# A change to a kernel

A Trainium2 kernel in raw Bass. Each change is traced through the code before it is run; then its result is given, and at the end why.

## The inputs

From the reference program:

~~~python
kernel_name = 'mk_metaformer_d1_conv_nchw128_r4_4e395d'
_drawn_inputs = setup_inputs
def setup_inputs(seed: int=0):
    np.random.seed(seed)
    _w = jnp.asarray
    def _rec_inputs():
        import jax
        import jax.numpy as jnp
        _gk = jax.random.key(seed)
        x = -7.109e-05 + 0.9999 * jax.random.normal(jax.random.fold_in(_gk, 1), (8, 32, 64, 64), jnp.float32)
        return x
    x = _rec_inputs()
    def _L0_conv_setup():
        import jax, jax.numpy as jnp
        import numpy as np
        HEADS = 4
        WS = 8
        EPS = 1e-06
        key = jax.random.key(seed)
        k1, k2, k3 = jax.random.split(key, 3)
        B, C, H, W = (8, 32, 64, 64)
        x = jax.random.normal(k1, (B, C, H, W), dtype=jnp.float32)
        norm_w = jnp.ones((C,), dtype=jnp.float32)
        norm_b = jnp.zeros((C,), dtype=jnp.float32)
        qkv_w = jax.random.normal(k2, (3 * C, C), dtype=jnp.float32) * C ** (-0.5)
        qkv_b = jnp.zeros((3 * C,), dtype=jnp.float32)
        proj_w = jax.random.normal(k3, (C, C), dtype=jnp.float32) * C ** (-0.5)
        proj_b = jnp.zeros((C,), dtype=jnp.float32)
        return {'x': x, 'norm_w': norm_w, 'norm_b': norm_b, 'qkv_w': qkv_w, 'qkv_b': qkv_b, 'proj_w': proj_w, 'proj_b': proj_b}
    _L0_conv_all = _L0_conv_setup()
    _L0_conv_in = {k: v for k, v in _L0_conv_all.items() if k in ('norm_w', 'norm_b', 'qkv_w', 'qkv_b', 'proj_w', 'proj_b')}
    del _L0_conv_all
    def _L0_ffn_setup():
        import jax, jax.numpy as jnp
        import numpy as np
        B, N, D, C, E, K = (8, 2048, 32, 32, 8, 2)
        key = jax.random.key(seed)
        k0, k1, k2 = jax.random.split(key, 3)
        x = jax.random.normal(k0, (B, N, D), dtype=jnp.float32)
        router_w = jax.random.normal(k1, (D, E), dtype=jnp.float32) * 0.05
        router_b = jnp.zeros((E,), dtype=jnp.float32)
        expert_w = jax.random.normal(k2, (E, D, C), dtype=jnp.float32) * (1.0 / np.sqrt(D))
        expert_b = jnp.zeros((E, C), dtype=jnp.float32)
        return {'x': x, 'router_w': router_w, 'router_b': router_b, 'expert_w': expert_w, 'expert_b': expert_b}
    _L0_ffn_all = _L0_ffn_setup()
    _L0_ffn_in = {k: v for k, v in _L0_ffn_all.items() if k in ('router_w', 'router_b', 'expert_w', 'expert_b')}
    del _L0_ffn_all
    return {'x': x, 'L0_conv_norm_w': _L0_conv_in['norm_w'], 'L0_conv_norm_b': _L0_conv_in['norm_b'], 'L0_conv_qkv_w': _L0_conv_in['qkv_w'], 'L0_conv_qkv_b': _L0_conv_in['qkv_b'], 'L0_conv_proj_w': _L0_conv_in['proj_w'], 'L0_conv_proj_b': _L0_conv_in['proj_b'], 'L0_ffn_router_w': _L0_ffn_in['router_w'], 'L0_ffn_router_b': _L0_ffn_in['router_b'], 'L0_ffn_expert_w': _L0_ffn_in['expert_w'], 'L0_ffn_expert_b': _L0_ffn_in['expert_b']}
def setup_inputs(seed=0):
    import zlib
    import numpy as np
    out = dict(_drawn_inputs(seed))
    spreads = {'L0_conv_norm_w': (1.0, 0.2),
     'L0_conv_norm_b': (0.0, 0.1),
     'L0_conv_qkv_b': (0.0, 0.1),
     'L0_conv_proj_b': (0.0, 0.1),
     'L0_ffn_router_b': (0.0, 0.1),
     'L0_ffn_expert_b': (0.0, 0.1)}
    factors = {}
    for name, (base, spread) in spreads.items():
        noise = np.random.default_rng([zlib.crc32(name.encode()), seed]).standard_normal(out[name].shape)
        drawn = base * np.exp(spread * noise) if base else spread * noise
        out[name] = jnp.asarray(drawn.astype(out[name].dtype))
    for name, factor in factors.items():
        out[name] = (out[name] * factor).astype(out[name].dtype)
    return out
~~~

## The kernel

This version passes the check below. Parts that the changes do not touch are left out, as marked.

~~~python
from contextlib import ExitStack
import concourse.bass as bass
from concourse import mybir
B, C, H, W = 8, 32, 64, 64
HEADS, WS, E = 4, 8, 8
D = C // HEADS
TOK = WS * WS
NW = W // WS
P = 128
IMG = P // C
GROUPS = B // IMG
CHUNK = WS * W
BANDS = H // WS
CHUNKS = GROUPS * BANDS
QUAD = 4
QUADS = CHUNKS // QUAD
PAIRS = IMG // 2
HALVES = HEADS // 2
SPLITS, SLOTS = 3, 4
# ... lines 20 to 33 left out
def metaformer_block(nc, io):
    x_v = io["x"].rearrange("(g b) c y x -> g (b c) (y x)", b=IMG)
    out_v = io["out"].rearrange("(g b) c (n y) x -> (b c) g n (y x)", b=IMG, y=WS)
    with ExitStack() as ctx:
        def sb(name, shape, dt=F32):
            return ctx.enter_context(nc.sbuf_tensor(name, shape, dt))
        def sem(name):
            return ctx.enter_context(nc.semaphore(name))
# ... lines 42 to 47 left out
        x_rep = stage[:, :].rearrange("p (s b n) -> p s b n", s=SLOTS, b=IMG)
        centred = x_win
# ... lines 50 to 53 left out
        v_cols = sb("v_cols", [P, 2, NW * IMG * HALVES, 2, 2, D])
        v_flat = v_cols[:].rearrange("p u g b n d -> p (u g b n d)")
# ... lines 56 to 62 stand in the diff
        mean_flat = sb("mean_flat", [P, PIECES * (C + 1)])
        mean_pieces = [mean_flat[:, r * C:r * C + C] for r in range(PIECES)]
# ... lines 65 to 77 left out
        gate_copy = [q_sb, k_sb]
# ... lines 79 to 87 left out
        const, at = {}, 0
# ... lines 89 to 106 left out
        psum = ctx.enter_context(nc.psum_tensor("psum", [P, 8, 512], F32))
        bank = [psum[:, i, :] for i in range(8)]
        SHARED, OUT_BANK, TURN_BANKS = 0, 1, (6, 7)
        score_banks = psum[:, 2:6, :]
        x_loaded = [sem(f"x_loaded{q}") for q in range(QUADS)]
# ... lines 112 to 121 left out
        ln1, ln2 = norm_sems("ln1"), norm_sems("ln2")
# ... lines 123 to 141 left out
        score_ps = sem("score_ps")
        max_done = sem("max_done")
        shifted_done = sem("shifted_done")
# ... lines 145 to 147 left out
        o_turned = sem("o_turned")
# ... lines 149 to 151 left out
        proj_ps = sem("proj_ps")
        proj_kept = sem("proj_kept")
# ... lines 154 to 160 stand in the diff
        rep_ps = sem("rep_ps")
        rep_done = sem("rep_done")
# ... lines 163 to 166 left out
        gate_ps = sem("gate_ps")
        scaled_done = sem("scaled_done")
        gate_copied = sem("gate_copied")
        pool_scaled = sem("pool_scaled")
        y_step = sem("y_step")
        summed = sem("summed")
# ... lines 173 to 182 stand in the diff
        def wide(k):
            return small[:, k, :].unsqueeze(2).to_broadcast([P, CHUNK // E, E])
        def g(t):
            return t.rearrange("p (g e) -> p g e", e=E)
        class Gates:
            def __init__(self, quad):
                at = [x_win[:, (quad * QUAD + k) * CHUNK:(quad * QUAD + k + 1) * CHUNK] for k in range(QUAD)]
                self.logit, self.b = at[0], at[0]
# ... lines 191 to 205 stand in the diff
        def _(sp):
            per = BANDS // QUAD
            start = CHUNK
            sp.dma_start(stage[:, 0:start], x_v[0, :, 0:start]).then_inc(x_start_loaded, 16)
            for q in range(QUADS):
                skip = start if q == 0 else 0
                sp.dma_start(stage[:, q * QUAD * CHUNK + skip:(q + 1) * QUAD * CHUNK],
# ... lines 213 to 219 stand in the diff
                                 gate_parts[32 * j:32 * j + 32, :, :]).then_inc(gates_in[j], 16)
            def repeat_tokens(c):
# ... lines 222 to 238 stand in the diff
                    repeat_tokens(c + 3)
                if c % QUAD == 2 and c // QUAD + 1 < QUADS:
                    move_gates(c // QUAD + 1)
                sp.wait_ge(summed, c + 1)
                sp.dma_start(out_v[:, c // BANDS, c % BANDS, :], out_sb[:, c % 2, :]).then_inc(stored[c % 2], 16)
            for u in range(2):
                sp.wait_ge(stored[u], CHUNKS // 2 * 16)
        @block.gpsimd
        def _(pool):
# ... lines 248 to 264 left out
            def divide(n, hf):
                pool.wait_ge(o_recip, n * 2 + (hf + 1))
                t = o_tok[:, hf, :, :]
                for p in range(PAIRS):
                    last = pool.tensor_tensor(
# ... lines 270 to 272 left out
                        .to_broadcast([P, 8, 2, D]), ALU.mult)
                last.then_inc(o_normed, 1)
            def residual(n):
                pool.wait_ge(proj_kept, n + 1 + X2)
                at = slice(n * CHUNK, n * CHUNK + CHUNK)
                pool.tensor_tensor(act_all[:, at], proj_sb[:, :], x_win[:, at], ALU.add).then_inc(x2_done, 1)
# ... lines 279 to 282 left out
                pool.wait_ge(first_half, firsts[0])
            def equal(out, a, b):
# ... lines 285 to 291 stand in the diff
                elif n in (6, 14):
                    one = pool.tensor_tensor(g(w.b), g(w.a), rank8, ALU.mult)
                elif n == 8:
                    one = equal(g(w.mask1), g(w.b), wide(best_rank))
                elif n == 9:
                    follow(pool.tensor_scalar(w.rest, w.mask1, FAR, None, ALU.mult))
                    one = pool.tensor_tensor(w.rest, w.rest, w.logit_t, ALU.add)
                elif n == 11:
                    one = pool.tensor_tensor(small[:, near, :], small[:, second, :], small[:, best, :], ALU.subtract)
                elif n == 12:
                    one = pool.tensor_tensor(small[:, gap, :], small[:, near, :], small[:, rden, :], ALU.mult)
                elif n == 13:
                    one = equal(g(w.a), g(w.rest), wide(second))
                elif n == 16:
                    one = equal(g(w.mask2), g(w.b), wide(second_rank))
                elif n == 21:
                    one = pool.tensor_tensor(g(w.a), g(w.mask1), wide(p_best), ALU.mult)
                elif n == 22:
                    one = pool.tensor_tensor(g(w.b), g(w.mask2), wide(p_second), ALU.mult)
                elif n == 23:
# ... lines 312 to 324 stand in the diff
                    if 0 <= k < 4:
                        for n in EARLY_STEPS[k][part]:
                            gates(quad, n)
            divide(0, 0)
            for m in range(1, CHUNKS):
                early(m, 0)
                divide(m - 1, 1)
                early(m, 1)
                divide(m, 0)
                residual(m - 1)
            divide(CHUNKS - 1, 1)
# ... lines 336 to 352 stand in the diff
                        early(CHUNKS, 1)
# ... lines 354 to 360 stand in the diff
        def centre(pe, sems, quad, j, source, half=None, banks=(0, 1)):
            c = quad * QUAD + j
            if half != 1:
                pe.wait_ge(sems["squared"], c + (1 + XC - len(banks)))
            one = nc.tensor.matmul(bank[banks[j % len(banks)]][:, cols(half)], const["c_centre"][:, :], source(c, half),
                                   start=True, stop=True)
            if half != 0:
                one.then_inc(sems["centred_ps"], 1)
        def variances(pe, sems, quad, at=2):
            pe.wait_ge(sems["std_ready"], quad + ONE)
            pe.wait_ge(sems["squared"], quad * QUAD + (QUAD + XC))
# ... lines 372 to 376 left out
        CENTRE_BANKS, VAR_BANK = (0, 1, 2), 7
        def first_squares(quad, j):
            return (squares if quad % 2 == 0 else probs)[:, j, :]
        def piece_variances(pe, quad):
            pe.wait_ge(ln1["std_ready"], quad + ONE)
            pe.wait_ge(ln1["squared"], quad * QUAD + (QUAD + XC))
# ... lines 383 to 387 left out
            last.then_inc(ln1["var_ps"], 1)
        def piece_spread(pe, quad):
            pe.wait_ge(ln1["rstd_ready"], quad + (1 + ONE))
            pe.wait_ge(ln1["normed"], quad * QUAD + NORMED)
            for r in range(PIECES):
                for j in range(QUAD):
# ... lines 394 to 396 left out
                    if r == PIECES - 1:
                        one.then_inc(ln1["rstd_ps"], 1)
        def square(act, sems, quad, j, target, banks=(0, 1)):
            c = quad * QUAD + j
            centred = bank[banks[j % len(banks)]]
            act.wait_ge(sems["centred_ps"], c + 1)
            nc.scalar.activation(target[:, bass.ds(c * CHUNK, CHUNK)], centred[:, :], ACT.Copy)
            if j == 0:
                act.wait_ge(sems["var_ps"], quad + ONE)
            nc.scalar.activation(squares[:, j, :], centred[:, :], ACT.Square).then_inc(sems["squared"], 1)
        def first_square(act, quad, j):
            c = quad * QUAD + j
            bank_at = bank[CENTRE_BANKS[c % 3]]
            act.wait_ge(ln1["centred_ps"], c + 1)
            nc.scalar.activation(act_all[:, bass.ds(c * CHUNK, CHUNK)], bank_at[:, :], ACT.Copy)
            if j == 0 and quad >= 2:
                act.wait_ge(ln1["var_ps"], quad - 1 + ONE)
            nc.scalar.activation(first_squares(quad, j), bank_at[:, :], ACT.Square).then_inc(ln1["squared"], 1)
        def deviations(act, sems, quad, eps, at=VAR_BANK):
            act.wait_ge(sems["var_ps"], quad + (1 + ONE))
            act.wait_ge(sems["rstd_ready"], quad + ONE)
            nc.scalar.activation(std[:, 0:PIECE], bank[at][:, 0:PIECE], ACT.Sqrt, bias=eps
                                 ).then_inc(sems["std_ready"], 1)
        def normalise(dve, sems, quad, j, target, banks):
            c = quad * QUAD + j
            at = bass.ds(c * CHUNK, CHUNK)
            dve.wait_ge(sems["rstd_ps"], c + (1 + ONE))
            nc.vector.tensor_tensor(target[:, at], target[:, at], bank[banks[j % len(banks)]][:, :],
                                    ALU.mult).then_inc(sems["normed"], 1)
        @block.tensor
        def _(pe):
# ... lines 428 to 440 left out
            def first_centre(quad, js):
                for j in js:
# ... lines 443 to 447 left out
                    if c >= 3:
                        pe.wait_ge(ln1["squared"], c - 2 + XC)
                    nc.tensor.matmul(bank[CENTRE_BANKS[c % 3]][:, :], const["c_centre"][:, :], natural(c, None),
                                     start=True, stop=True).then_inc(ln1["centred_ps"], 1)
# ... lines 452 to 463 left out
            def queries(m):
                pe.wait_ge(x_cur_ready, m + 1)
                pe.wait_ge(proj_kept, m + 1)
                nc.tensor.matmul(bank[0][:, :], const["c_wq"][:, :], x_cur[:, :],
                                 start=True, stop=True).then_inc(q_ps, 1)
# ... lines 469 to 472 left out
            def values(m):
                pe.wait_ge(k_done, m + 1)
                after_early(m - 1)
                for w in range(NW):
                    for hl in range(2):
                        last = nc.tensor.matmul(bank[SHARED][64 * hl:64 * hl + 64, w * 64:w * 64 + 64],
                                                x_cur[:, w * TOK:w * TOK + TOK], const["c_wv"][:, hl, :],
                                                start=True, stop=True)
                last.then_inc(v_ps, 1)
            def scores(m, u, hf):
# ... lines 483 to 485 left out
                pe.wait_ge(shifted_done, m * 4 + hf * 2)
# ... lines 487 to 494 left out
                last.then_inc(score_ps, 1)
            def turn(n, v):
                if v % 2 == 0:
                    pe.wait_ge(shifted_done, n * 4 + (v // 2 + 1))
# ... lines 499 to 505 left out
            def weigh(n, u, v):
# ... lines 507 to 509 left out
                if v % 4 == 0:
                    pe.wait_ge(o_turned, n * 2 + hf)
# ... lines 512 to 522 left out
            def project(n, at=SHARED):
                pe.wait_ge(o_back, n * 2 + 2)
                nc.tensor.matmul(bank[at][:, :], const["c_wp"][:, :], o_chan[:, :],
                                 start=True, stop=True).then_inc(proj_ps, 1)
            def tokens(c, half):
                at = cols(half)
                return act_all[:, bass.ds(c * CHUNK + at.start, at.stop - at.start)]
            def chunk(m, u, first=False, final=False):
                before = (m - 1, 1 - u)
                for hf in range(2):
# ... lines 533 to 535 left out
                        at, back = before, NW
                    behind = not (first and hf == 0)
# ... lines 538 to 552 stand in the diff
                        weigh(*at, back - 2)
# ... lines 554 to 559 stand in the diff
                        pe.wait_ge(regroup_ready, 2)
                        nc.tensor.matmul(bank[SHARED][:, 0:2 * P], regroup[:, :], sel_sum[:, :], start=True, stop=True)
                        nc.tensor.matmul(bank[SHARED][:, 2 * P:2 * P + 2 * C], const["c_centre"][:, :],
# ... lines 563 to 569 left out
            def router(quad, at=SHARED):
                pe.wait_ge(ln2["squared"], quad * QUAD + (QUAD + XC))
                for j in range(QUAD):
                    cols_at = (quad * QUAD + j) * CHUNK
                    last = nc.tensor.matmul(bank[at][32 * j:32 * j + 32, :], const["c_router"][:, 0, 0:C],
                                            centred[:, cols_at:cols_at + CHUNK], start=True, stop=True)
                last.then_inc(logits_ps, 1)
            def early_norm(m):
                quad, k = (m - 2) // 6, (m - 2) % 6
                if 0 <= quad < EARLY:
                    pe.wait_ge(k_done, m + 2)
                    if k < QUAD:
                        pe.wait_ge(x2_done, quad * QUAD + k + 1 + X2)
# ... lines 583 to 587 left out
            def after_early(m):
                quad, k = (m - 2) // 6, (m - 2) % 6
                if 0 <= quad < EARLY:
                    if k < QUAD:
                        pe.wait_ge(ln2["squared"], quad * QUAD + k + 1 + XC)
                    elif k == QUAD:
                        pe.wait_ge(ln2["std_ready"], quad + 1 + ONE)
# ... lines 595 to 609 left out
            def replicate(c, first_bank):
                for b in range(2):
                    rows = slice(32 * b, 32 * b + 32)
                    last = nc.tensor.matmul(bank[first_bank + b][:, :], centre_rep[rows, :],
                                            act_all[rows, c * CHUNK:c * CHUNK + CHUNK], start=True, stop=True)
                last.then_inc(rep_ps, 1)
            def gate_pair(c, eh, pair):
                if pair == 0:
                    wait_past(pe, gate_copied, c * 2 + eh)
                    wait_past(pe, scaled_done, c * 4 + (2 * eh - 1))
                else:
                    wait_past(pe, scaled_done, c * 4 + 2 * eh)
# ... lines 622 to 626 left out
                last.then_inc(gate_ps, 1)
            def experts(c, eh):
                pe.wait_ge(scaled_done, c * 4 + (2 * eh + 2))
                pe.wait_ge(pool_scaled, c * 2 + (eh + 1))
                for b in range(IMG):
                    last = nc.tensor.matmul(bank[6 + c % 2][32 * b:32 * b + 32, :], we_centred[:, eh, :],
                                            scaled[eh][:, b, :], start=False, stop=(eh == 1),
                                            skip_group_check=True)
# ... lines 635 to 658 stand in the diff
                    else:
                        variances(pe, ln2, quad, at=0)
                        router(quad, at=1)
            turn(CHUNKS - 1, NW - 2)
# ... lines 663 to 677 stand in the diff
                        pe.wait_ge(gates_in[c % QUAD], c // QUAD * 16 + 16)
                    gate_pair(c, eh, 0)
                    gate_pair(c, eh, 1)
# ... lines 681 to 686 stand in the diff
                        bias(c)
            experts(CHUNKS - 1, 1)
        @block.scalar
        def _(act):
            for sems in (ln1, ln2):
                act.sem_inc(sems["squared"], XC)
                act.sem_inc(sems["std_ready"], ONE)
            act.sem_inc(exp_done, EXP)
            act.sem_inc(proj_kept, X2)
# ... lines 696 to 701 left out
            nc.scalar.activation(std[:, 0:3], const["c_eps"][:, :], ACT.Sqrt)
            for quad in range(QUADS):
# ... lines 704 to 715 left out
            def copy_queries(m, u):
                act.wait_ge(q_ps, m + 1)
                nc.scalar.activation(q_two[:, u, :], bank[0][:, :], ACT.Identity, bias=qb_scaled[:, 0:1],
                                     scale=SCALE).then_inc(q_done, 1)
# ... lines 720 to 724 left out
            def mask_keys(m, u, h):
                if h == 0:
                    act.wait_ge(k_done, m + 1)
                one = nc.scalar.activation(k_head[:, u, h, :], k_sb[:, :], ACT.Copy,
# ... lines 729 to 731 left out
            def copy_values(m, u):
                act.wait_ge(v_ps, m + 1)
                for hl in range(2):
                    nc.scalar.activation(v_cols[64 * hl:64 * hl + 64, u, :, hl, 0, :],
                                         bank[SHARED][64 * hl:64 * hl + 64, :].rearrange("p (g d) -> p g d", d=D),
                                         ACT.Copy).then_inc(v_done, 1)
            def exps(n, w):
                act.wait_ge(turned_ps, n * NW + (w + 1 + TURNED))
                nc.scalar.activation(probs[:, w % 4, :], bank[TURN_BANKS[w % 2]][:, :], ACT.Exp).then_inc(exp_done, 1)
            def keep_projection(n):
                act.wait_ge(proj_ps, n + 1 + ONE)
                act.wait_ge(x2_done, n + X2)
                nc.scalar.activation(proj_sb[:, :], bank[SHARED][:, :], ACT.Identity, bias=proj_bias[:, 0:1]
# ... lines 745 to 770 stand in the diff
                    if k < QUAD:
                        square(act, ln2, quad, k, centred, banks=(SHARED,))
# ... lines 773 to 776 left out
            def early_gates(m, hf):
                for quad in range(EARLY):
                    k = m - (6 * quad + 8)
                    if (k, hf) == (1, 1):
                        gate_exps(quad)
# ... lines 782 to 788 stand in the diff
                    behind = not (first and hf == 0)
                    if hf == 0 and not final:
# ... lines 791 to 804 stand in the diff
                    if hf == 0 and not final:
                        mask_keys(m + 1, 1 - u, 0)
                    elif not final:
                        mask_keys(m + 1, 1 - u, 3)
                    exps(m, 4 * hf + 1)
                    if hf == 1 and not first:
# ... lines 811 to 813 left out
                    if hf == 0 and not final:
# ... lines 815 to 819 left out
            deviations(act, ln1, QUADS - 1, const["c_eps"][:, 0:1])
            act.wait_ge(x_win_ready, CHUNKS)
            copy_queries(0, 0)
# ... lines 823 to 826 left out
            copy_values(0, 0)
            instance_deviation(1)
            chunk(0, 0, first=True)
            for m in range(1, CHUNKS):
                chunk(m, m % 2, final=(m == CHUNKS - 1))
            def copy_gates(c, eh):
                act.wait_ge(gate_ps, c * 4 + (2 * eh + 1))
# ... lines 834 to 855 stand in the diff
                        if n == 0:
                            gate_exps(due)
                        else:
                            gate_copies(due, n)
                    if (c, eh) == (0, 0):
                        early_gates(CHUNKS, 1)
                    if (c, eh) == (0, 1):
                        early_gates(CHUNKS + 1, 0)
# ... lines 864 to 878 stand in the diff
                dve.wait_ge(ln1["normed"], c + (1 + NORMED))
                nc.vector.bn_stats(stats[:, bass.ds(c, 1), :].rearrange("p a s -> p (a s)"),
# ... lines 881 to 885 left out
            def instance_affine(g):
# ... lines 887 to 889 left out
                nc.vector.tensor_scalar(inst[:, 2, g:g + 1], inst[:, 1, g:g + 1], const["c_nw"][:, 0:1], None,
                                        ALU.mult).then_inc(inst_step, 1)
                dve.wait_ge(inst_step, g * 4 + 3)
                nc.vector.tensor_tensor(inst[:, 3, g:g + 1], moments[:, g, 0:1], inst[:, 2, g:g + 1],
                                        ALU.mult).then_inc(inst_step, 1)
# ... lines 895 to 897 left out
                nc.vector.tensor_scalar(inst_t[:, at], inst[:, 3, g:g + 1].to_broadcast([P, BANDS]),
                                        -1.0, const["c_nb"][:, 0:1], ALU.mult, ALU.add).then_inc(affine_ready, 1)
# ... lines 900 to 902 left out
            def reciprocals_first(quad):
                dve.wait_ge(ln1["std_ready"], quad + (1 + ONE))
                nc.vector.reciprocal(rstd_first[:, quad, :], std[:, 0:PIECE]).then_inc(ln1["rstd_ready"], 1)
            def constants():
# ... lines 907 to 916 left out
                nc.vector.tensor_copy(spread_pieces[:, :, :].rearrange("p (a r) n -> p a (r n)", a=2),
                                      psum[:, 3:5, :]).then_inc(spread_ready, 1)
# ... lines 919 to 952 left out
            def shift(m, hf, pp):
                unit = hf * 2 + pp
                dve.wait_ge(score_ps, m * 2 + (hf + 1))
# ... lines 956 to 960 left out
                nc.vector.tensor_tensor(shifted_unit[:, unit % 2, :, :, :], t,
                                        m_t.unsqueeze(3).to_broadcast([P, IMG, HEADS, TOK]),
                                        ALU.add).then_inc(shifted_done, 1)
            def divide(n, hf):
                dve.wait_ge(pv_ps, n * NW + (4 * hf + 4))
                t = o_tok[:, hf, :, :]
                nc.vector.transpose(t.rearrange("p g c -> p (g c)"), bank[OUT_BANK][:, :]).then_inc(o_turned, 1)
                dve.wait_ge(o_turned, n * 2 + (hf + 1))
                nc.vector.reciprocal(o_rden[:, hf, :], t.rearrange("p g (b n d) -> p (g b) n d", b=2, n=2)[:, :, 1, 0]
                                     ).then_inc(o_recip, 1)
            def turn_back(n, hf):
                dve.wait_ge(o_normed, n * 2 + (hf + 1))
                dve.wait_ge(proj_ps, n + ONE)
                nc.vector.transpose(o_chan[:, hf * 256:hf * 256 + 256],
                                    o_norm[:, hf, :, :].rearrange("p g c -> p (g c)")).then_inc(o_back, 1)
            def residual(n, bank_at=0):
                dve.wait_ge(proj_ps, n + 1 + ONE)
                at = bass.ds(n * CHUNK, CHUNK)
                nc.vector.scalar_tensor_tensor(out=act_all[:, at], in0=bank[bank_at][:, :], scalar=proj_bias[:, 0:1],
# ... lines 980 to 986 stand in the diff
                    one = v.transpose(w.std_t, std_two[:, quad % 2, :])
                elif n == 1:
                    one = v.reciprocal(small[:, rden, :], g(w.std_t)[:, :, 0])
                elif n == 2:
                    dve.wait_ge(raw_done, quad + 1)
                    one = v.scalar_tensor_tensor(out=w.logit, in0=std_two[:, quad % 2, :], scalar=const["c_rb"][:, 0:1],
                                                 in1=raw_logits[:, :], op0=ALU.mult, op1=ALU.add)
# ... lines 994 to 1012 left out
                elif n == 13:
                    one = v.tensor_tensor(g(w.a), g(w.rest), wide(second), ALU.is_equal)
# ... lines 1015 to 1023 left out
                elif n == 19:
                    one = v.tensor_tensor(small[:, p_best, :], small[:, near, :], small[:, rden, :], ALU.mult)
                elif n == 20:
                    one = v.tensor_tensor(small[:, p_second, :], small[:, e_gap, :], small[:, p_best, :], ALU.mult)
                elif n == 21:
                    one = v.tensor_tensor(g(w.a), g(w.mask1), wide(p_best), ALU.mult)
                elif n == 23:
# ... lines 1031 to 1037 stand in the diff
                for quad in range(EARLY):
                    for n in EARLY_STEPS.get((m - 6 * quad, hook), ()):
                        gates(quad, n)
            def chunk(m, first=False):
                for hf in range(2):
                    shift(m, hf, 0)
                    if not first:
                        turn_back(m - 1, hf)
                    shift(m, hf, 1)
                    if hf == 0 and first:
                        instance_affine(1)
                        selectors()
                    if hf == 0 and not first:
                        divide(m - 1, 1)
                        early(m, 1)
                    if hf == 1:
                        divide(m, 0)
                        if first:
                            dve.wait_ge(gate_sel_ps, 1)
                            nc.vector.tensor_copy(we_centred[:, :, :].rearrange("p a n -> p (a n)"),
                                                  bank[SHARED][:, 2 * P:2 * P + 2 * C])
                            nc.vector.tensor_copy(gate_sel[:, :], bank[SHARED][:, 0:2 * P]).then_inc(gate_sel_ready, 1)
                        early(m, 8)
            chunk(0, first=True)
            for m in range(1, CHUNKS):
                chunk(m)
            def combine(c):
                dve.wait_ge(y_step, c * 2 + 2)
                wait_past(dve, stored[c % 2], c // 2 * 16)
                nc.vector.tensor_tensor(
                    out_sb[:, c % 2, :].rearrange("p (y win x) -> p win y x", win=NW, y=WS),
                    bank[6 + c % 2][:, :].rearrange("p (win y x) -> p win y x", win=NW, y=WS),
# ... lines 1070 to 1103 stand in the diff
    f = np.float32
    eye = np.eye(IMG, dtype=f)
    w = {k[len("L0_"):]: np.asarray(v) for k, v in i.items() if k != "x"}
    qkv = w["conv_qkv_w"].reshape(3, C, C)
    qkv_b = w["conv_qkv_b"].reshape(3, C)
# ... lines 1109 to 1115 left out
    wv = np.zeros((IMG, C, 2, IMG, HALVES, D), f)
    for b in range(IMG):
        wv[b, :, :, b] = qkv[2].T.reshape(C, HALVES, 2, D).transpose(0, 2, 1, 3)
    eb = np.zeros((QUAD, IMG, E, QUAD, IMG, C), f)
# ... lines 1120 to 1168 left out
~~~

## The check

Each version is built for the chip and then run in the instruction-level simulator with its race detector on. The run must end, and the outputs must be finite and agree with the reference within bounds. A version can fail by a data race, a semaphore race, a deadlock, NaN or inf, wrong values, a read of memory that it has not written, or a refusal by the build. The simulator fills memory that was never written with NaN and refuses most reads of bytes that still belong to an earlier tile. The race detector takes semaphore waits and drains, with what follows from them, as order. Queue order serves between TensorE's matmuls and transposes, except in the row-tile case below; on another engine it does not order a compute instruction's write after an earlier compute instruction's read, whatever the distance. It also counts as data races, when nothing orders them, two engines on one PSUM bank and 32-partition quadrant, reads included; two matmuls from different row tiles of one tiling mode into one bank and quadrant; and two Pool instructions in which different Q7 cores both read or both write the same 16 partitions, the cores being counted from each operand's start partition. A wait on an engine's compute instruction covers its earlier compute instructions. Most reads of SBUF or PSUM bytes last written under another tensor's name are refused, padding included.

## Change 1, to the kernel above

~~~diff
--- before.py
+++ after.py
@@ -56,7 +56,8 @@
         squares = sb("squares", [P, QUAD, CHUNK])
         probs = sb("probs", [P, 4, CHUNK])
         scaled = [shifted, probs]
-        std = sb("std", [P, CHUNK])
+        std_pair = sb("std_pair", [P, 2, CHUNK])
+        std = std_pair[:, 0, :]
         std_two = sb("std_two", [P, 2, CHUNK])
         raw_logits = sb("raw_logits", [P, CHUNK])
         rstd_first = sb("rstd_first", [P, QUADS, PIECE])
@@ -154,7 +155,7 @@
         x2_done = sem("x2_done")
         first_half = sem("first_half")
         logits_ps = sem("logits_ps")
-        gate_step = sem("gate_step")
+        gate_step = [sem(f"gate_step{q}") for q in range(QUADS)]
         gate_exp = sem("gate_exp")
         gates_in = [sem(f"gates_in{j}") for j in range(QUAD)]
         reps_in = [sem(f"reps_in{k}") for k in range(SLOTS)]
@@ -173,10 +174,18 @@
         stored = [sem(f"stored{u}") for u in range(2)]
         XC, NORMED, X2, TURNED, EXP, ONE = 2, 4, 3, 2, 2, 1
         GATE_OPS = 30
-        ACT_STEPS = (25, 27)
-        POOL_STEPS = (6, 14, 22, 26, 28, 29)
         EARLY = 2
         REP_FIRST = 2
+        def slot(c):
+            return (c + 1) % SLOTS
+        def repeated(c):
+            first = 4 * IMG if slot(c) in (slot(0), slot(1)) else 8
+            return 16 * (first + c // SLOTS * 8)
+        def wait_tokens(engine, c, images):
+            if c < REP_FIRST or images == 2:
+                engine.wait_ge(reps_in[slot(c)], repeated(c))
+            if c >= REP_FIRST:
+                engine.wait_ge(rep_done, (c - REP_FIRST) * 2 + images)
         def wait_past(engine, s, n):
             if n > 0:
                 engine.wait_ge(s, n)
@@ -191,15 +200,15 @@
                 self.logit_t, self.mask2 = at[1], at[1]
                 self.a, self.sum = at[2], at[2]
                 self.mask1 = at[3]
-                self.std_t, self.rest = std[:, :], std[:, :]
+                self.std_t, self.rest = std_pair[:, quad % 2, :], std_pair[:, quad % 2, :]
         spaces = [Gates(quad) for quad in range(QUADS)]
         best, second, best_rank, second_rank, gap, e_gap, total, p_best, p_second, rden, near = range(11)
         rank8 = const["c_rank"][:, :].unsqueeze(1).to_broadcast([P, CHUNK // E, E])
         def late_half(quad, h):
-            return 2 * QUAD * (quad - EARLY) + 6 + h
+            return 2 * QUAD * (quad - EARLY) + 4 + h
         LATE_POOL = [[] for _ in range(2 * CHUNKS)]
         for quad in range(EARLY, QUADS):
-            for h, n in ((1, 6), (3, 14), (5, 22), (7, 26), (8, 28), (8, 29)):
+            for h, n in ((1, 6), (4, 14), (6, 22), (7, 23), (8, 26), (8, 27), (9, 29)):
                 LATE_POOL[late_half(quad, h)] += [(quad, n)]
         block = ctx.enter_context(nc.Block())
         @block.sync
@@ -213,7 +222,7 @@
                              x_v[q // per, :, (q % per) * QUAD * CHUNK + skip:(q % per + 1) * QUAD * CHUNK]
                              ).then_inc(x_loaded[q], 16)
             def move_gates(quad):
-                sp.wait_ge(gate_step, quad * GATE_OPS + (GATE_OPS - 1 + ONE))
+                sp.wait_ge(gate_step[quad], GATE_OPS + ONE)
                 for j in range(QUAD):
                     at = (quad % 2 * QUAD + j) * CHUNK
                     sp.dma_start(gate_rows[:, at:at + CHUNK],
@@ -222,17 +231,17 @@
                 sp.wait_ge(x2_done, c + 1 + X2)
                 if c >= SLOTS:
                     sp.wait_ge(y_step, (c - SLOTS) * 2 + 2)
-                elif c >= 2:
-                    sp.wait_ge(score_ps, (CHUNKS - SLOTS + c) * 2 + 2)
-                for b in range(2, IMG):
+                elif c >= 1:
+                    sp.wait_ge(score_ps, min(CHUNKS - 2 + c, CHUNKS) * 2)
+                for b in range(0 if c < REP_FIRST else 2, IMG):
                     for e in range(4):
-                        sp.dma_start(x_rep[C * e:C * e + C, c % SLOTS, b, :],
+                        sp.dma_start(x_rep[C * e:C * e + C, slot(c), b, :],
                                      act_all[C * b:C * b + C, c * CHUNK:c * CHUNK + CHUNK]
-                                     ).then_inc(reps_in[c % SLOTS], 16)
-            for c in range(2):
-                repeat_tokens(c)
+                                     ).then_inc(reps_in[slot(c)], 16)
+            repeat_tokens(0)
             sp.wait_ge(filled, 4)
             move_gates(0)
+            repeat_tokens(1)
             repeat_tokens(2)
             for c in range(CHUNKS):
                 if c + 3 < CHUNKS:
@@ -285,7 +294,7 @@
                 follow(pool.tensor_tensor(out, a, b, ALU.subtract))
                 return pool.tensor_scalar(out, out, 0.0, None, ALU.is_equal)
             def gates(quad, n):
-                pool.wait_ge(gate_step, quad * GATE_OPS + (n + ONE))
+                pool.wait_ge(gate_step[quad], n + ONE)
                 w = spaces[quad]
                 if n == 5:
                     one = equal(g(w.a), g(w.logit_t), wide(best))
@@ -312,13 +321,13 @@
                     one = pool.tensor_tensor(w.sum, w.a, w.b, ALU.add)
                 elif n == 26:
                     one = pool.tensor_tensor(w.a, w.rest, gate_parts[:, 0, :], ALU.subtract)
-                elif n == 28:
+                elif n == 29:
                     one = pool.tensor_tensor(gate_parts[:, 2, :], w.a, gate_parts[:, 1, :], ALU.subtract)
                 else:
                     one = pool.tensor_tensor(gate_f32[:, quad % 2 * CHUNK:(quad % 2 + 1) * CHUNK], w.rest,
                                              std_two[:, quad % 2, :], ALU.mult)
-                one.then_inc(gate_step, 1)
-            EARLY_STEPS = (((5, 6), (8, 9)), ((11, 12, 13, 14), (16,)), ((21, 22, 23), (26,)), ((28, 29), ()))
+                one.then_inc(gate_step[quad], 1)
+            EARLY_STEPS = (((5, 6), (8, 9)), ((11, 12, 13, 14), (16,)), ((21, 22, 23), (26, 27)), ((29,), ()))
             def early(m, part):
                 for quad in range(EARLY):
                     k = m - (6 * quad + 8)
@@ -336,17 +345,17 @@
             early(CHUNKS, 0)
             def scale(c, eh):
                 if eh == 0:
-                    pool.wait_ge(rep_done, c * 2 + 1)
+                    wait_tokens(pool, c, 1)
                 pool.wait_ge(gate_copied, c * 2 + (eh + 1))
                 wait_past(pool, y_step, c * 2 + eh - 1)
-                pool.tensor_tensor(scaled[eh][:, 0, :], x_rep[:, c % SLOTS, 0, :], gate_copy[eh][:, :],
+                pool.tensor_tensor(scaled[eh][:, 0, :], x_rep[:, slot(c), 0, :], gate_copy[eh][:, :],
                                    ALU.mult).then_inc(pool_scaled, 1)
             for c in range(CHUNKS):
                 for eh in range(2):
                     h = 2 * c + eh
                     late = [(q, n) for q, n in LATE_POOL[h]]
                     for quad, n in late:
-                        if n in (14, 22):
+                        if n == 23:
                             gates(quad, n)
                     scale(c, eh)
                     if h == 0:
@@ -354,7 +363,7 @@
                     if h == 1:
                         early(CHUNKS + 1, 0)
                     for quad, n in late:
-                        if n not in (14, 22):
+                        if n != 23:
                             gates(quad, n)
         def cols(half):
             return slice(0, CHUNK) if half is None else slice(half * CHUNK // 2, (half + 1) * CHUNK // 2)
@@ -538,15 +547,20 @@
                     if behind:
                         turn(at[0], back - 2)
                         weigh(*at, back - 4)
-                    if not final:
-                        if hf == 0:
-                            queries(m + 1)
-                        else:
-                            values(m + 1)
+                    if final and hf == 0:
+                        pe.wait_ge(proj_kept, m + 2)
+                        pe.wait_ge(x2_done, EARLY * QUAD + 2 + X2)
+                        centre(pe, ln2, EARLY, 0, tokens, banks=(SHARED,))
+                    elif hf == 0:
+                        queries(m + 1)
+                    elif not final:
+                        values(m + 1)
                     if behind:
                         turn(at[0], back - 1)
                         weigh(*at, back - 3)
-                    if hf == 0 and not final:
+                    if final and hf == 0:
+                        centre(pe, ln2, EARLY, 1, tokens, banks=(SHARED,))
+                    elif hf == 0:
                         keys(m + 1)
                     turn(m, 4 * hf)
                     if behind:
@@ -554,6 +568,8 @@
                     if hf == 1 and not first:
                         if not final:
                             pe.wait_ge(v_done, m * 2 + 4)
+                        else:
+                            pe.wait_ge(ln2["squared"], EARLY * QUAD + 2 + XC)
                         project(m - 1)
                     if hf == 1 and first:
                         pe.wait_ge(v_done, m * 2 + 4)
@@ -635,24 +651,31 @@
                 last.then_inc(y_step, 1)
             def bias(c):
                 wait_past(pe, summed, c - 1)
+                if c == 1:
+                    pe.wait_ge(x2_done, CHUNKS + X2)
                 quad = c // QUAD
-                pe.wait_ge(gate_step, quad * GATE_OPS + (GATE_OPS + ONE))
+                pe.wait_ge(gate_step[quad], GATE_OPS + ONE)
                 nc.tensor.matmul(bank[6 + c % 2][:, :], const["c_eb"][:, c % QUAD, :],
                                  gate_f32[:, quad % 2 * CHUNK:(quad % 2 + 1) * CHUNK],
                                  start=True, stop=False, skip_group_check=True)
             def side(c, eh):
-                quad, k, ahead = c // QUAD + 2, c % QUAD, c + REP_FIRST
+                quad, k, ahead = (c + 1) // QUAD + EARLY, (c + 1) % QUAD, c + REP_FIRST
                 if eh == 0 and ahead < CHUNKS:
-                    pe.wait_ge(x2_done, CHUNKS + X2)
-                    if quad < QUADS:
-                        if 1 <= k <= 2:
+                    if k == 0:
+                        quad, k = quad - 1, QUAD
+                    if c == 0:
+                        pe.wait_ge(o_turned, CHUNKS * 2)
+                    elif quad < QUADS:
+                        if k <= 2:
                             pe.wait_ge(ln2["squared"], quad * QUAD + 2 * k + XC)
                         elif k == 3:
                             pe.wait_ge(ln2["std_ready"], quad + (1 + ONE))
                             pe.wait_ge(raw_done, quad + 1)
                     replicate(ahead, 0)
                 if eh == 1 and quad < QUADS and k < 3:
-                    pe.wait_ge(rep_done, ahead * 2 + 2)
+                    if c == 0:
+                        pe.wait_ge(x2_done, CHUNKS - 1 + X2)
+                    pe.wait_ge(rep_done, c * 2 + 2)
                     if k < 2:
                         centre(pe, ln2, quad, 2 * k, tokens)
                         centre(pe, ln2, quad, 2 * k + 1, tokens)
@@ -663,15 +686,11 @@
             weigh(CHUNKS - 1, 1, NW - 4)
             turn(CHUNKS - 1, NW - 1)
             weigh(CHUNKS - 1, 1, NW - 3)
-            pe.wait_ge(shifted_done, CHUNKS * 4)
-            replicate(0, 2)
-            replicate(1, 4)
             weigh(CHUNKS - 1, 1, NW - 2)
             weigh(CHUNKS - 1, 1, NW - 1)
-            project(CHUNKS - 1, at=OUT_BANK)
+            pe.wait_ge(shifted_done, CHUNKS * 4)
             pe.wait_ge(proj_kept, CHUNKS - 1 + X2)
             pe.wait_ge(exp_done, CHUNKS * NW + EXP)
-            pe.wait_ge(rep_done, REP_FIRST * 2)
             for c in range(CHUNKS):
                 for eh in range(2):
                     if eh == 0:
@@ -681,6 +700,8 @@
                     side(c, eh)
                     if eh == 1:
                         experts(c, 0)
+                        if c == 0:
+                            project(CHUNKS - 1, at=TURN_BANKS[1])
                     else:
                         if c >= 1:
                             experts(c - 1, 1)
@@ -745,26 +766,28 @@
                                      ).then_inc(proj_kept, 1)
             def token_deviations(quad):
                 act.wait_ge(ln2["var_ps"], quad + (1 + ONE))
-                wait_past(act, gate_step, (quad - 1) * GATE_OPS + ONE if quad >= 2 else 0)
+                if quad >= 2:
+                    act.wait_ge(gate_step[quad - 2], GATE_OPS + ONE)
                 nc.scalar.activation(std_two[:, quad % 2, :], bank[SHARED][:, :], ACT.Sqrt,
                                      bias=const["c_eps"][:, 1:2]).then_inc(ln2["std_ready"], 1)
             def gate_exps(quad):
-                act.wait_ge(gate_step, quad * GATE_OPS + (13 + ONE))
+                act.wait_ge(gate_step[quad], 13 + ONE)
                 nc.scalar.activation(small[:, e_gap, :], small[:, gap, :], ACT.Exp).then_inc(gate_exp, 1)
             def keep_logits(quad, at=SHARED):
                 act.wait_ge(logits_ps, quad + 1)
-                wait_past(act, gate_step, (quad - 1) * GATE_OPS + (3 + ONE) if quad >= 1 else 0)
+                if quad >= 1:
+                    act.wait_ge(gate_step[quad - 1], 3 + ONE)
                 nc.scalar.activation(raw_logits[:, :], bank[at][:, :], ACT.Copy).then_inc(raw_done, 1)
             def gate_copies(quad, step):
-                act.wait_ge(gate_step, quad * GATE_OPS + (step + ONE))
+                act.wait_ge(gate_step[quad], step + ONE)
                 if step == 25 and quad > 0:
                     for j in range(QUAD):
                         act.wait_ge(gates_in[j], quad * 16)
                 if step == 25:
                     one = nc.scalar.activation(gate_parts[:, 0, :], spaces[quad].rest, ACT.Copy)
-                if step == 27:
+                if step == 28:
                     one = nc.scalar.activation(gate_parts[:, 1, :], spaces[quad].a, ACT.Copy)
-                one.then_inc(gate_step, 1)
+                one.then_inc(gate_step[quad], 1)
             def early_norm(m):
                 quad, k = (m - 2) // 6, (m - 2) % 6
                 if 0 <= quad < EARLY:
@@ -782,7 +805,7 @@
                     if (k, hf) == (2, 1):
                         gate_copies(quad, 25)
                     if (k, hf) == (3, 0):
-                        gate_copies(quad, 27)
+                        gate_copies(quad, 28)
             def chunk(m, u, first=False, final=False):
                 for hf in range(2):
                     n, back = (m, 4) if hf == 1 else (m - 1, NW)
@@ -791,14 +814,17 @@
                         current(m + 1)
                     if behind:
                         exps(n, back - 2)
-                    if not final:
-                        if hf == 0:
-                            copy_queries(m + 1, 1 - u)
-                        else:
-                            copy_values(m + 1, 1 - u)
+                    if final and hf == 0:
+                        square(act, ln2, EARLY, 0, centred, banks=(SHARED,))
+                    elif hf == 0:
+                        copy_queries(m + 1, 1 - u)
+                    elif not final:
+                        copy_values(m + 1, 1 - u)
                     if behind:
                         exps(n, back - 1)
-                    if hf == 0 and not final:
+                    if final and hf == 0:
+                        square(act, ln2, EARLY, 1, centred, banks=(SHARED,))
+                    elif hf == 0:
                         copy_keys(m + 1)
                     early_gates(m, hf)
                     exps(m, 4 * hf)
@@ -834,22 +860,20 @@
                 wait_past(act, pool_scaled, c * 2 + eh - 1)
                 nc.scalar.activation(gate_copy[eh][:, :], bank[2][:, :], ACT.Copy).then_inc(gate_copied, 1)
             def keep_tokens(c, first_bank):
-                act.wait_ge(rep_ps, c + 1)
+                act.wait_ge(rep_ps, c + 1 - REP_FIRST)
                 wait_past(act, y_step, (c - SLOTS) * 2 + 2)
                 for b in range(2):
-                    nc.scalar.activation(x_rep[:, c % SLOTS, b, :], bank[first_bank + b][:, :], ACT.Copy
+                    nc.scalar.activation(x_rep[:, slot(c), b, :], bank[first_bank + b][:, :], ACT.Copy
                                          ).then_inc(rep_done, 1)
             exps(CHUNKS - 1, NW - 2)
             exps(CHUNKS - 1, NW - 1)
-            keep_tokens(0, 2)
-            keep_tokens(1, 4)
             late_act = {}
             for quad in range(EARLY, QUADS):
-                for h, n in ((3, 0), (6, 25), (8, 27)):
+                for h, n in ((4, 0), (8, 25), (9, 28)):
                     late_act[late_half(quad, h)] = (quad, n)
             for c in range(CHUNKS):
                 for eh in range(2):
-                    quad, h = c // QUAD + EARLY, c % QUAD * 2 + eh
+                    quad, k = (c + 1) // QUAD + EARLY, (c + 1) % QUAD
                     copy_gates(c, eh)
                     if c * 2 + eh in late_act:
                         due, n = late_act[c * 2 + eh]
@@ -864,15 +888,15 @@
                     if eh == 0 and c + REP_FIRST < CHUNKS:
                         keep_tokens(c + REP_FIRST, 0)
                     if eh == 1 and quad < QUADS:
-                        if h < QUAD:
-                            square(act, ln2, quad, h - 1, centred)
-                            square(act, ln2, quad, h, centred)
-                        elif h == 5:
+                        if k < 2:
+                            square(act, ln2, quad, 2 * k, centred)
+                            square(act, ln2, quad, 2 * k + 1, centred)
+                        elif k == 2:
                             token_deviations(quad)
                             keep_logits(quad, at=1)
         @block.vector
         def _(dve):
-            for s, k in ((ln1["normed"], NORMED), (x2_done, X2), (gate_step, ONE),
+            for s, k in ((ln1["normed"], NORMED), (x2_done, X2), *((one, ONE) for one in gate_step),
                          (ln1["rstd_ready"], ONE)):
                 dve.sem_inc(s, k)
             def statistics(c):
@@ -980,7 +1004,7 @@
                                                in1=x_win[:, at], op0=ALU.add, op1=ALU.add).then_inc(x2_done, 1)
             v = nc.vector
             def gates(quad, n):
-                dve.wait_ge(gate_step, quad * GATE_OPS + (n + ONE))
+                dve.wait_ge(gate_step[quad], n + ONE)
                 w = spaces[quad]
                 if n == 0:
                     dve.wait_ge(ln2["std_ready"], quad + (1 + ONE))
@@ -1031,7 +1055,7 @@
                     one = v.tensor_tensor(w.sum, w.a, w.b, ALU.add)
                 elif n == 24:
                     one = v.transpose(w.rest, w.sum)
-                one.then_inc(gate_step, 1)
+                one.then_inc(gate_step[quad], 1)
             EARLY_STEPS = {(6, 8): (0, 1), (7, 8): (2, 3, 4), (8, 1): (7,), (8, 8): (10,), (9, 1): (15,),
                            (9, 8): (17, 18, 19, 20), (10, 1): (24,)}
             def early(m, hook):
@@ -1070,34 +1094,33 @@
                     act_all[:, c * CHUNK:c * CHUNK + CHUNK].rearrange("p (win y x) -> p win y x", win=NW, y=WS),
                     ALU.add).then_inc(summed, 1)
             divide(CHUNKS - 1, 1)
-            turn_back(CHUNKS - 1, 0)
-            turn_back(CHUNKS - 1, 1)
-            dve.wait_ge(x2_done, CHUNKS - 1 + X2)
-            residual(CHUNKS - 1, bank_at=OUT_BANK)
-            SLOT_STEPS = ((0, 1), (2, 3), (4, 5), (7,), (8,), (9, 10), (11, 12, 13), (), (15, 16),
-                          (17, 18, 19, 20), (21,), (), (23, 24), (), (), ())
-            def steps(c, slot):
-                quad, at = (c - 3) // QUAD + EARLY, (c - 3) % QUAD * 4 + slot
+            HALF_STEPS = ((0, 1, 2), (3, 4, 5), (7, 8), (9, 10, 11, 12), (13,), (15, 16), (17, 18, 19, 20, 21), (24,))
+            def steps(c, eh):
+                quad, at = (c - 2) // QUAD + EARLY, (c - 2) % QUAD * 2 + eh
                 if EARLY <= quad < QUADS:
-                    for n in SLOT_STEPS[at]:
+                    for n in HALF_STEPS[at]:
                         gates(quad, n)
             for c in range(CHUNKS):
-                dve.wait_ge(rep_done, c * 2 + 2)
-                dve.wait_ge(reps_in[c % SLOTS], (c // SLOTS + 1) * 8 * 16)
+                wait_tokens(dve, c, 2)
                 for eh in range(2):
                     wait_past(dve, y_step, c * 2 + eh - 1)
                     dve.wait_ge(gate_ps, c * 4 + (2 * eh + 1))
-                    nc.vector.tensor_tensor(scaled[eh][:, 1, :], x_rep[:, c % SLOTS, 1, :], bank[3][:, :],
+                    nc.vector.tensor_tensor(scaled[eh][:, 1, :], x_rep[:, slot(c), 1, :], bank[3][:, :],
+                                            ALU.mult).then_inc(scaled_done, 1)
+                    dve.wait_ge(gate_ps, c * 4 + (2 * eh + 2))
+                    nc.vector.tensor_tensor(scaled[eh][:, 2:4, :], x_rep[:, slot(c), 2:4, :], psum[:, 4:6, :],
                                             ALU.mult).then_inc(scaled_done, 1)
                     if (c, eh) == (0, 0):
-                        early(CHUNKS, 1)
-                    steps(c, 2 * eh)
-                    dve.wait_ge(gate_ps, c * 4 + (2 * eh + 2))
-                    nc.vector.tensor_tensor(scaled[eh][:, 2:4, :], x_rep[:, c % SLOTS, 2:4, :], psum[:, 4:6, :],
-                                            ALU.mult).then_inc(scaled_done, 1)
+                        turn_back(CHUNKS - 1, 0)
+                        turn_back(CHUNKS - 1, 1)
+                    if (c, eh) == (0, 1):
+                        dve.wait_ge(x2_done, CHUNKS - 1 + X2)
+                        residual(CHUNKS - 1, bank_at=TURN_BANKS[1])
                     if eh == 0 and c >= 1:
                         combine(c - 1)
-                    steps(c, 2 * eh + 1)
+                    if (c, eh) == (0, 0):
+                        early(CHUNKS, 1)
+                    steps(c, eh)
             combine(CHUNKS - 1)
 def _layout(i):
     import numpy as np
~~~

### Trace

1. Hunks in order.
- `std` becomes half of `std_pair` (+2 KiB per partition).
- `gate_step` becomes four semaphores.
- `slot`, `repeated` and `wait_tokens` are new.
- Gate scratch `std_t/rest` alternates by quad.
- `LATE_POOL`, `late_act` and `HALF_STEPS` are rescheduled. Step 27 is now `gate_f32` on Pool, 28 the ACT copy and 29 `gate_parts[:, 2]`.
- SP repeats all four images for chunks 0 and 1.
- The final attention chunk centres chunks 8 and 9 through bank 0.
- `side` shifts by one chunk.
- `replicate(0/1)` and their `keep_tokens` vanish.
- `project(15)` moves into the expert loop in bank 7, with its `turn_back` and `residual`.

2. Are all 30 gate steps issued once per quad? Late DVE: 0–5, 7–13, 15–21, 24. Late Pool: 6, 14, 22, 23, 26, 27, 29. ACT: 25, 28. Early Pool has 5, 6, 8, 9, 11–14, 16, 21–23, 26, 27, 29; early DVE has 0–4, 7, 10, 15, 17–20, 24. Both sets are complete. Each step waits `n + ONE` and adds one, so each semaphore is a single chain ending at 31, the count that `move_gates` and `bias` wait for.

3. Can the late order lock? For quad 2, halves count from 4. DVE issues 0–2 at 4, 3–5 at 5, 7–8 at 6, 9–12 at 7, 13 at 8, 15–16 at 9, 17–21 at 10 and 24 at 11. Pool issues 6 at 5, 14 at 8, 22 at 10, 23 at 11 before its scale, 26–27 at 12 and 29 at 13. ACT does the exp at 8, step 25 at 12 and step 28 at 13. Each waits on the same or an earlier half, and same-half waits point at work that does not need the waiter. At half 13 Pool holds (2,29) then (3,6); DVE issues quad 3's step 5 there without needing Pool. The last late half is 8+4+9 = 21, inside 32.

4. Separate semaphores remove the order between quads; does the shared `small` race? Quad 3 step 1 writes `rden` at half 12. DVE has already waited `gate_step[2] >= 25` for step 24, covering steps 0–23, including Pool's step 22 read of `p_second`. The early pair has the same cover: step 24 of quad 0 at m=10, step 0 of quad 1 at m=12.

5. Other shared gate buffers.
- `raw_logits`: ACT waits `gate_step[quad-1] >= 4`, after step 2's read.
- `std_two` and `std_pair`, same parity: `token_deviations` waits `gate_step[quad-2] >= 31`, and DVE step 0 waits its `std_ready`.
- `gate_parts`: step 25 waits `gates_in >= quad*16`, and 28 and 29 follow in the chain.
- `gate_f32`: quad 2's step 27 runs after `scale(6,0)`, whose `gate_copied >= 13` implies PE passed `bias(3)`. Quad 3's is at half 20, after `bias(7)`.

6. Slots: `slot(0..3)` = 1, 2, 3, 0. Chunk 0 issues 16 DMAs, adding 256, and `repeated(0)` is 16*16 = 256. Chunk 4 adds 128, and `repeated(4)` is 16*24 = 384. Chunk 2 adds 128, and `repeated(2)` is 128. Reuse waits `y_step >= (c-4)*2+2`, which follows full consumption, so two generations never mix on one semaphore. The Trainium skill's DMA page warns about two in-flight DMAs sharing a semaphore; only the full total is awaited here.

7. What do the DMA bytes overwrite in `stage`? Before, slot 2 waited score count 30 and slot 3 waited 32. Now chunk 1 (slot 2) waits min(15,16)*2 = 30, chunk 2 (slot 3) waits 32, and chunk 3 (slot 0) waits 32. These agree by physical slot, and slot 0 waits more. Slot 1 images 0 and 1 are new at this early time: chunk 0 waits only `x2_done`. Whether another view occupies columns 2048–3071 lies in left-out lines 42–53. No printed line puts one there.

8. Are raw copies valid for images 0 and 1? `replicate` uses `centre_rep`, but `experts` uses the same `we_centred[:, eh, :]` for every b, and images 2 and 3 were already raw DMA copies. Centring twice equals centring once, so values agree.

9. Final attention chunk, m=15. PE waits `proj_kept >= 17` (projection 13 read; the offset is 3) and `x2_done >= 13` (chunks 0–9 exist). `centre(2,0)` needs squared >= 10, met by quads 0 and 1 plus XC. `centre(2,1)` needs 11, so bank 0 is read before it is rewritten. `project(14)` waits 12, both squares. ACT's square waits `var_ps >= 3`, freeing `squares`. ACT's order exps, square, exps, square matches PE's turn, centre, turn, centre, so no cycle arises.

10. First expert trip. PE holds `shifted_done` 64, `proj_kept` 18 and all exps, freeing banks 2–7 and 0. `side(0,0)` waits `o_turned >= 32`, freeing bank 1, then `replicate(2,0)`. ACT's `rep_ps >= 1` and rep_done base c-2 fit; it writes slot 3. `side(0,1)` waits `rep_done >= 2` and then centres chunks 10 and 11.

11. `project(15)` waits `o_back >= 32`. DVE issues both `turn_back`s in half 0, needing `o_normed` from Pool before its loop and `proj_ps >= 16`, PE's `project(14)`, before its own. PE writes bank 7. DVE residual at (0,1) waits `x2_done >= 18`, then `proj_ps`. `bias(1)`, the next bank 7 writer, waits `x2_done >= 19`. DVE reaches that residual needing from PE's expert loop only gate pairs of chunk 0, already issued. No cycle.

12. Banks 0/1 in later `side` calls. c=1: squared >= 14. c=2: `std_ready` and `raw_done >= 3`. c=3 adds no explicit wait before `replicate(5)`. Does it overwrite `replicate(4)` unread? `gate_pair(3,0,0)` waits `gate_copied >= 6`, the copy of (2,1), which ACT issues after `keep_tokens(4)`. That closes c=3, c=7 and every c beyond 7. c=3, eh=1 waits `rep_done >= 8`, exactly chunk 5. c=4 waits squared >= 16.

13. SP at c=6 repeats chunk 9, then waits quad 2's step 29 at half 13; tokens for chunk 6 came at SP c=3 and `combine(6)` needs only store 4. At c=10 the same holds with half 21. ACT at (0,0) needs step 24 of quad 1, which DVE issues after its turn-backs, and `move_gates(0)`, which precedes the score-gated repeats.

14. Operands: `std_pair[:, q, :]` is a plain SBUF view, and residual reads one PSUM tensor. Bytes are written before they are read. The full SBUF total cannot be formed.

15. No certain fault was found. The riskiest new access is the early DMA into slot 1 images 0 and 1, whose neighbours are partly unseen; the other is bank 7's reuse, closed by `pe.wait_ge(x2_done, CHUNKS + X2)`. The forecast is a pass, with a data race in `stage` as the residual risk.

Verdict before the run: it passes the check (chance of passing: 80 in 100).

### Result

The version passed the check.

## Why change 1 passed

A near version failed with a data race:

~~~text
PsumBankConflict: PSUM bank conflict (core 0): PE WRITE(psum) and the earlier Activation READ(psum) both use PSUM bank 0, partitions 0-31, and nothing orders them: the earlier instruction is Activation instruction #342 and engine PE is only synchronized with Activation instructions through #340.
Prior Instruction I-5179 : ACT Activation wait:S[x2_done]>=16 out=[dt.float32@proj_sb_set:[[512, 128], [1, 512]]] in=[dt.float32@psum_set:[[4096, 128], [1, 512]], dt.float32@proj_bias_set:[[1, 128], [1, 1]], 1, 0] func=ActivationFunctionType.Identity  update:S[proj_kept]++1
[cut]
~~~

From that version to this one:

~~~diff
--- before.py
+++ after.py
@@ -549,5 +549,5 @@
                         weigh(*at, back - 4)
                     if final and hf == 0:
-                        pe.wait_ge(proj_kept, m + 1)
+                        pe.wait_ge(proj_kept, m + 2)
                         pe.wait_ge(x2_done, EARLY * QUAD + 2 + X2)
                         centre(pe, ln2, EARLY, 0, tokens, banks=(SHARED,))
~~~

The easiest place to break was the new write to `bank[0]` at the start of the final attention chunk. There `m` is 15, and the last projection PE has issued is `project(13)`, which also used `SHARED`. `keep_projection(13)` reads that bank on Activation.

`proj_kept` starts at `X2` = 3, so that read is complete only at 3 + 14 = 17. `pe.wait_ge(proj_kept, m + 2)` waits for exactly 17. The other waits before `centre` do not cover it: `x2_done` >= 13 reaches residual 9, and `squared` >= 10 is met by quads 0 and 1.

The near version waited `m + 1` = 16, which only covers `keep_projection(12)`. Its message names an Activation read of bank 0 with `wait:S[x2_done]>=16`. That is `n + X2` with `n` = 13, updating `proj_kept`. PE was synchronized only through #340, and the read is #342. The PE instruction is cut from the message; it is likely the first `centre` matmul.

The bound `m + 1` is right inside `queries(m)`, where `queries(15)` waits 16 in chunk 14 and follows `project(12)`. The new centre stands one chunk later. The deciding rule is in the check and the PSUM page: two engines on one bank and quadrant need an order between them.

On a chip. No chip run of this version is shown, and a pass in the simulator leaves that open.

The trace in hindsight. The forecast was right. Step 9 decided it: 17 means projection 13 was read, and `centre(2,1)` at 11 and `project(14)` at 12 recount correctly.

One bound in step 12 is wrong as written: "`std_ready` and `raw_done >= 3`". For c=2 the code waits `std_ready` for `quad + (1 + ONE)` = 4, and only `raw_done` for 3. The closing argument is unaffected.

Step 7 rested on left-out lines for slot 1, images 0 and 1; the pass settles that doubt for the checker. Step 15 ranked that DMA and bank 7 as riskiest, while the near run failed on bank 0. Step 14 left the SBUF total unformed; the build accepted it.

To carry over. When work on a shared PSUM bank is moved to a later loop trip than the code whose wait it borrows, recount the semaphore, start offset included, against the last reader of that bank at the new place.
